# A change to a kernel

A Trainium2 kernel in Tile for eight cores. Each change is traced through the code before it is run; then its result is given, and at the end why.

## The reference

~~~python
import numpy as np
import jax
import jax.numpy as jnp
def _softmax(x, axis=-1):
    return jax.nn.softmax(x, axis=axis)
def _gelu(x):
    return jax.nn.gelu(x, approximate=True)
def _silu(x):
    return jax.nn.silu(x)
def _sigmoid(x):
    return jax.nn.sigmoid(x)
def _layernorm(x, axis=-1, eps=1e-05):
    m = jnp.mean(x, axis=axis, keepdims=True)
    v = jnp.var(x, axis=axis, keepdims=True)
    return (x - m) / jnp.sqrt(v + eps)
def _scatter_add(tgt, idx, src, axis=0):
    return tgt.at[idx].add(src)
def _segment_sum(src, seg, n):
    return jax.ops.segment_sum(src, seg, n)
kernel_name = 'mk_sandwich_d1_jaxref_r2_b403cd'
def setup_float32(seed: int=0):
    np.random.seed(seed)
    _w = jnp.asarray
    def _L0_attn_setup():
        import jax, jax.numpy as jnp
        import numpy as np
        H = 16
        W = 64
        NEG = -1000000000.0
        def _neighborhood(t, nb):
            tp = jnp.pad(t, ((0, 0), (W, W), (0, 0), (0, 0)))
            idx = jnp.arange(nb)[:, None] * W + jnp.arange(3 * W)[None, :]
            return tp[:, idx]
        key = jax.random.key(0)
        k0, k1, k2 = jax.random.split(key, 3)
        B, N, C = (2, 2048, 512)
        x = jax.random.normal(k0, (B, N, C), dtype=jnp.float32)
        w_qkv = jax.random.normal(k1, (C, 3 * C), dtype=jnp.float32) * 0.02
        w_out = jax.random.normal(k2, (C, C), dtype=jnp.float32) * 0.02
        b_out = jnp.zeros((C,), dtype=jnp.float32)
        return {'x': x, 'w_qkv': w_qkv, 'w_out': w_out, 'b_out': b_out}
    _L0_attn_in = _L0_attn_setup()
    def _L0_ffn_setup():
        import jax, jax.numpy as jnp
        import numpy as np
        B, N, D = (4, 1024, 512)
        SPARSITY = 0.01
        key = jax.random.key(0)
        k1, k2, k3 = jax.random.split(key, 3)
        x = jax.random.normal(k1, (B, N, D), dtype=jnp.float32)
        spatial = jax.random.normal(k2, (D, D), dtype=jnp.float32) * 0.02
        freq = jnp.fft.fft(spatial, axis=-1)
        k = int(D * SPARSITY)
        mag = jnp.abs(freq)
        kth = jax.lax.top_k(mag, k)[0][:, -1:]
        w_sparse = jnp.where(mag >= kth, freq, 0.0 + 0j)
        bias = jax.random.normal(k3, (D,), dtype=jnp.float32) * 0.01
        return {'x': x, 'w_freq_real': jnp.real(w_sparse).astype(jnp.float32), 'w_freq_imag': jnp.imag(w_sparse).astype(jnp.float32), 'bias': bias}
    _L0_ffn_in = _L0_ffn_setup()
    _d = {'L0_attn_x': _L0_attn_in['x'], 'L0_attn_w_qkv': _L0_attn_in['w_qkv'], 'L0_attn_w_out': _L0_attn_in['w_out'], 'L0_attn_b_out': _L0_attn_in['b_out'], 'L0_ffn_w_freq_real': _L0_ffn_in['w_freq_real'], 'L0_ffn_w_freq_imag': _L0_ffn_in['w_freq_imag'], 'L0_ffn_bias': _L0_ffn_in['bias']}
    _x0 = _d['L0_attn_x']
    _d['L0_attn_x'] = jax.random.normal(jax.random.fold_in(jax.random.key(0), 1), (2, 8192, 512), dtype=_x0.dtype)
    del _x0
    return _d
def reference_float32(L0_attn_x, L0_attn_w_qkv, L0_attn_w_out, L0_attn_b_out, L0_ffn_w_freq_real, L0_ffn_w_freq_imag, L0_ffn_bias):
    def _L0_attn_ref(x, w_qkv, w_out, b_out):
        import jax, jax.numpy as jnp
        import numpy as np
        H = 16
        W = 64
        NEG = -1000000000.0
        def _neighborhood(t, nb):
            tp = jnp.pad(t, ((0, 0), (W, W), (0, 0), (0, 0)))
            idx = jnp.arange(nb)[:, None] * W + jnp.arange(3 * W)[None, :]
            return tp[:, idx]
        B, N, C = x.shape
        Dh = C // H
        scale = Dh ** (-0.5)
        pad = W // 2
        nb = N // W
        qkv = (x @ w_qkv).reshape(B, N, 3, H, Dh)
        q, k, v = (qkv[:, :, 0], qkv[:, :, 1], qkv[:, :, 2])
        qb = q.reshape(B, nb, W, H, Dh)
        kn = _neighborhood(k, nb)
        vn = _neighborhood(v, nb)
        logits = jnp.einsum('bnqhd,bnkhd->bhnqk', qb, kn) * scale
        q_idx = jnp.arange(W)[:, None]
        k_idx = jnp.arange(3 * W)[None, :]
        rel = k_idx - W - q_idx
        win = (rel >= -pad) & (rel <= pad - 1)
        j_abs = jnp.arange(nb)[:, None, None] * W + (k_idx[None] - W)
        valid = win[None] & (j_abs >= 0) & (j_abs < N)
        logits = jnp.where(valid[None, None], logits, NEG)
        attn_local = jax.nn.softmax(logits, axis=-1)
        out_local = jnp.einsum('bhnqk,bnkhd->bnqhd', attn_local, vn).reshape(B, N, H, Dh)
        kg = k[:, ::W]
        vg = v[:, ::W]
        lg = jnp.einsum('bnhd,bghd->bhng', q, kg) * scale
        attn_g = jax.nn.softmax(lg, axis=-1)
        out_global = jnp.einsum('bhng,bghd->bnhd', attn_g, vg)
        out = (out_local + out_global).reshape(B, N, C)
        return out @ w_out + b_out
    def _L0_ffn_ref(x, w_freq_real, w_freq_imag, bias):
        import jax, jax.numpy as jnp
        import numpy as np
        B, N, D = (4, 1024, 512)
        SPARSITY = 0.01
        w = jax.lax.complex(w_freq_real, w_freq_imag)
        x_freq = jnp.fft.fft(x, axis=-1)
        y_freq = jnp.einsum('bnd,do->bno', x_freq, w)
        y = jnp.real(jnp.fft.ifft(y_freq, axis=-1))
        return y + bias
    x = L0_attn_x
    x = x + _layernorm(_L0_attn_ref(_layernorm(x, axis=-1), L0_attn_w_qkv, L0_attn_w_out, L0_attn_b_out), axis=-1)
    x = x + _layernorm(_L0_ffn_ref(_layernorm(x, axis=-1), L0_ffn_w_freq_real, L0_ffn_w_freq_imag, L0_ffn_bias), axis=-1)
    return x
_drawn_inputs = setup_float32
def setup_float32(seed=0):
    import zlib
    import numpy as np
    out = dict(_drawn_inputs(seed))
    spreads = {'L0_attn_b_out': (0.0, 0.1)}
    factors = {'L0_ffn_bias': 8.0}
    for name, (base, spread) in spreads.items():
        noise = np.random.default_rng([zlib.crc32(name.encode()), seed]).standard_normal(out[name].shape)
        drawn = base * np.exp(spread * noise) if base else spread * noise
        out[name] = jnp.asarray(drawn.astype(out[name].dtype))
    for name, factor in factors.items():
        out[name] = (out[name] * factor).astype(out[name].dtype)
    return out
def setup_inputs():
    return {k: jnp.asarray(v).astype(jnp.bfloat16) for k, v in setup_float32(0).items()}
def reference(**inputs):
    out = reference_float32(**{k: v.astype(jnp.float32) for k, v in inputs.items()})
    return jax.tree.map(lambda v: v.astype(jnp.bfloat16), out)
~~~

## The kernel

This version passes the check below.

~~~python
import math
import ml_dtypes
import numpy as np
import concourse.bass as bass
from concourse import mybir
F32 = mybir.dt.float32
BF16 = mybir.dt.bfloat16
ACT = mybir.ActivationFunctionType
ALU = mybir.AluOpType
NT = 2048
C = 512
H = 16
DH = 32
W = 64
EPS = 1e-5
SCALE = DH ** -0.5
def input_shard_spec():
    return {}
def _bf(a):
    return np.ascontiguousarray(np.asarray(a, np.float32)).astype(ml_dtypes.bfloat16)
def _constants(nc):
    n = np.arange(C)
    ang = 2.0 * np.pi * ((n[:, None] * n[None, :]) % C) / C
    cos, sin = np.cos(ang), np.sin(ang)
    cs = np.stack([cos.reshape(4, 128, C), (-sin).reshape(4, 128, C)], 0)
    cs = cs.transpose(2, 0, 1, 3)
    rows = []
    for r in range(8):
        cr, sr = cos[:, 64 * r:64 * r + 64], sin[:, 64 * r:64 * r + 64]
        a = np.concatenate([cr, -sr], 1).reshape(4, 128, 128)
        b = np.concatenate([sr, cr], 1).reshape(4, 128, 128)
        rows.append(np.stack([a, b], 0).transpose(2, 0, 1, 3))
    k, q = np.arange(128)[:, None], np.arange(64)[None, :]
    band = ((k - q >= 0) & (k - q <= 63)).astype(np.float32)
    edges = np.zeros((8, 128, 2, 64), np.float32)
    for r in range(8):
        first, last = band.copy(), band.copy()
        if r % 4 == 0:
            first[:32] = 0
        if r % 4 == 3:
            last[96:] = 0
        edges[r, :, 0], edges[r, :, 1] = first, last
    return dict(
        cs=nc.inline_tensor(_bf(cs), name="k_cs"),
        csr=nc.inline_tensor(_bf(np.stack(rows, 0)), name="k_csr"),
        band=nc.inline_tensor(_bf(band), name="k_band"),
        edges=nc.inline_tensor(_bf(edges), name="k_edges"),
        ident=nc.inline_tensor(_bf(np.eye(128)), name="k_ident"),
    )
def kernel(tc, ins, outs):
    nc = tc.nc
    con = _constants(nc)
    x = ins["L0_attn_x"][:, :, :].rearrange("b n c -> (b n) c")
    out = outs[0][:, :, :].rearrange("b n c -> (b n) c")
    groups = [list(range(8))]
    pid = nc.sync.partition_id()
    QN = 256
    NP = NT // QN
    on_dve = [False]
    def evac(out_ap, in_ap, act):
        if act and not on_dve[0]:
            nc.scalar.copy(out_ap, in_ap)
        else:
            nc.vector.tensor_copy(out_ap, in_ap)
    with (
        tc.sbuf_pool(name="const", bufs=1) as kp,
        tc.sbuf_pool(name="big", bufs=1) as big,
        tc.sbuf_pool(name="work", bufs=2) as wk,
        tc.sbuf_pool(name="ppool", bufs=2) as pp,
        tc.sbuf_pool(name="small", bufs=8) as sm,
        tc.tile_pool(name="dram", bufs=1, space=bass.MemoryType.DRAM) as dp,
        tc.psum_pool(name="ps_s", bufs=1) as ps_s,
        tc.psum_pool(name="ps_o", bufs=1) as ps_o,
        tc.psum_pool(name="ps_m", bufs=2) as ps_m,
    ):
        setup = tc.sbuf_pool(name="setup", bufs=1)
        su = setup.__enter__()
        row0 = pid * NT
        xs = {}
        def load_x(i, parts=1):
            t = wk.tile([128, 4, C], BF16, name="xin", bufs=2)
            n = 4 // parts
            for a in range(parts):
                nc.sync.dma_start(
                    out=t[:, n * a:n * a + n],
                    in_=x[bass.ds(row0 + 512 * i + 128 * n * a, 128 * n), :].rearrange("(t p) c -> p t c", p=128),
                )
            xs[i] = t
        wqkv = kp.tile([128, 4, 3 * C], BF16, name="wqkv")
        wv = ins["L0_attn_w_qkv"][:, :].rearrange("(k p) n -> p k n", p=128)
        ident = kp.tile([128, 128], BF16, name="ident")
        load_x(0, 4)
        xh = su.tile([64, C], BF16, name="xh")
        rl = 32 * ((pid * 511) // 8)
        rr = 32 * (((pid + 1) * 511 + 7) // 8)
        nc.sync.dma_start(out=xh[0:32, :], in_=x[bass.ds(rl, 32), :])
        nc.sync.dma_start(out=xh[32:64, :], in_=x[bass.ds(rr, 32), :])
        xg = su.tile([128, C], BF16, name="xg")
        xgv = x.rearrange("(g s) c -> g s c", s=W)
        nc.sync.dma_start(out=xg[:], in_=xgv[bass.ds((pid // 4) * 128, 128), 0, :])
        for a in (0, 2):
            nc.sync.dma_start(out=wqkv[:, :, C * a:C * a + C], in_=wv[:, :, C * a:C * a + C])
        nc.scalar.dma_start(out=ident[:], in_=con["ident"][:, :])
        nc.scalar.dma_start(out=wqkv[:, :, C:2 * C], in_=wv[:, :, C:2 * C])
        band = kp.tile([128, 64], BF16, name="band")
        nc.sync.dma_start(out=band[:], in_=con["band"][:, :])
        edges = kp.tile([128, 2, 64], BF16, name="edges")
        nc.sync.dma_start(out=edges[:], in_=con["edges"][bass.ds(pid, 1), :, :, :].rearrange("o p e q -> p (o e) q"))
        load_x(1, 2)
        csr = su.tile([128, 2, 4, 128], BF16, name="csr")
        nc.sync.dma_start(
            out=csr[:], in_=con["csr"][bass.ds(pid, 1), :, :, :, :].rearrange("o p a k n -> p (o a) k n")
        )
        wfr = su.tile([128, 2, 4, C], BF16, name="wfr")
        nc.sync.dma_start(
            out=wfr[:, 0], in_=ins["L0_ffn_w_freq_real"][:, :].rearrange("(k p) n -> p k n", p=128)
        )
        nc.sync.dma_start(
            out=wfr[:, 1], in_=ins["L0_ffn_w_freq_imag"][:, :].rearrange("(k p) n -> p k n", p=128)
        )
        cs = su.tile([128, 2, 4, C], BF16, name="cs")
        nc.sync.dma_start(out=cs[:], in_=con["cs"][:, :, :, :])
        wo_raw = su.tile([128, 4, C], BF16, name="wo_raw")
        nc.sync.dma_start(
            out=wo_raw[:], in_=ins["L0_attn_w_out"][:, :].rearrange("(k p) n -> p k n", p=128)
        )
        bo_raw = su.tile([128, C], BF16, name="bo_raw")
        nc.sync.dma_start(out=bo_raw[:], in_=ins["L0_attn_b_out"][None, :].to_broadcast([128, C]))
        bf_raw = su.tile([128, C], BF16, name="bf_raw")
        nc.sync.dma_start(out=bf_raw[:], in_=ins["L0_ffn_bias"][None, :].to_broadcast([128, C]))
        nhalf = kp.tile([128, 2], F32, name="nhalf")
        nc.gpsimd.memset(nhalf[:], -0.5)
        def rsqrt_eps(dst, src):
            n, w = src.shape[0], src.shape[1]
            nc.gpsimd.tensor_scalar(dst, src, EPS, None, op0=ALU.add)
            nc.gpsimd.tensor_tensor(dst, dst, nhalf[:n, :w], op=ALU.pow)
        warm = su.tile([128, 512], BF16, name="warm")
        masks = []
        def make_masks():
            for v in range(3):
                m = kp.tile([128, 4, 64], BF16, name=f"mask{v}")
                nc.vector.tensor_copy(m[:], band[:, None, :].to_broadcast([128, 4, 64]))
                if v == 0:
                    nc.vector.tensor_copy(m[:, 0], edges[:, 0])
                if v == 2:
                    nc.vector.tensor_copy(m[:, 3], edges[:, 1])
                masks.append(m)
        xc = big.tile([128, 16, C], BF16, name="xc")
        mv = big.tile([128, 16, 2], F32, name="mv")
        xnT = big.tile([128, 4, NT + 64], BF16, name="xnT")
        xgT = big.tile([128, 4, 128], BF16, name="xgT")
        xn_of = {}
        ln_rs, ln_mv = {}, {}
        def x_tile(key):
            return {"h": lambda: xh[:, :], "g": lambda: xg[:, :]}.get(key, lambda: xs[key // 4][:, key % 4])()
        def ln_stats(*keys):
            n = len(keys)
            rows = 64 if keys[0] == "h" else 128
            m = mv[:, keys[0]:keys[0] + n] if isinstance(keys[0], int) else sm.tile([128, 1, 2], F32, name="mvx")
            for a, key in enumerate(keys):
                st = sm.tile([128, 6], F32, name="st")
                nc.vector.bn_stats(st[:rows], x_tile(key))
                nc.vector.bn_aggr(m[:rows, a], st[:rows])
            rs = sm.tile([128, 2], F32, name="rs1")
            rsqrt_eps(rs[:rows, :n], m[:rows, :, 1])
            for a, key in enumerate(keys):
                ln_rs[key], ln_mv[key] = rs[:rows, a:a + 1], m[:rows, a, 0:1]
        def ln_apply(*keys):
            for key in keys:
                rs, m = ln_rs.pop(key), ln_mv.pop(key)
                xn = wk.tile([128, C], BF16, name="xn", bufs=4)
                rows = rs.shape[0]
                nc.vector.tensor_scalar(xn[:rows], x_tile(key), m, rs, op0=ALU.subtract, op1=ALU.mult)
                xn_of[key] = xn
        def ln_centre(*tiles):
            for i in tiles:
                nc.gpsimd.tensor_tensor(
                    xc[:, i], xs[i // 4][:, i % 4], mv[:, i, 0:1].to_broadcast([128, C]), op=ALU.subtract
                )
        def transposed(xn, rows):
            pt = ps_m.tile([128, 4, 128], BF16, name="mm")
            for k in range(4):
                nc.tensor.transpose(pt[:, k, :rows], xn[:rows, 128 * k:128 * k + 128], ident[:rows, :rows])
            return pt
        def ln_pe(i, act=True):
            pt = transposed(xn_of.pop(i), 128)
            evac(xnT[:, :, 32 + 128 * i:160 + 128 * i], pt[:], act)
        kT = big.tile([128, 4, NT + 64], BF16, name="kT")
        kgT = big.tile([128, 4, 128], BF16, name="kgT")
        v1 = big.tile([128, 17, H, DH + 1], BF16, name="v1")
        v2 = big.tile([128, 16, H, DH + 1], BF16, name="v2")
        vg = big.tile([128, H, DH + 1], BF16, name="vg")
        nc.gpsimd.memset(v1[:, :, :, DH:DH + 1], 1.0)
        nc.gpsimd.memset(vg[:, :, DH:DH + 1], 1.0)
        def proj_T(dst, src, col, act=True):
            n = dst.shape[-1]
            p = ps_m.tile([128, 512], F32, name="mm")
            for k in range(4):
                nc.tensor.matmul(
                    p[:, :n], lhsT=wqkv[:, k, col:col + 128], rhs=src[:, k, :], start=k == 0, stop=k == 3
                )
            evac(dst, p[:, :n], act)
        def proj_v(dst, src, rows, act=True):
            p = ps_m.tile([128, 512], F32, name="mm")
            for k in range(4):
                nc.tensor.matmul(
                    p[:rows], lhsT=src[:, k, :], rhs=wqkv[:, k, 2 * C:3 * C], start=k == 0, stop=k == 3
                )
            evac(dst, p[:rows].rearrange("p (h d) -> p h d", d=DH), act)
        qTs = {}
        def q_item(c, g, lo=0, hi=512):
            def fn():
                if c not in qTs:
                    qTs[c] = wk.tile([128, 4, 512], BF16, name="qT")
                proj_T(qTs[c][:, g, lo:hi], xnT[:, :, 512 * c + 32 + lo:512 * c + 32 + hi], 128 * g)
            return (1.05 * (hi - lo) / 512 + .05, fn)
        def k_item(lo, hi, g):
            def fn():
                proj_T(kT[:, g, lo:hi], xnT[:, :, lo:hi], C + 128 * g)
            return (1.05 * (hi - lo) / 512 + .05, fn)
        def kg_item(g):
            return (0.3, lambda: proj_T(kgT[:, g], xgT[:, :, :], C + 128 * g))
        def v_item(j):
            def fn():
                rows = 128 if j < 16 else 64
                proj_v(v1[:rows, j, :, 0:DH], xnT[:, :, 128 * j:128 * j + rows], rows)
            return (1.05, fn)
        def v2_item(p):
            def fn():
                lo, hi = 2 * p, 2 * p + 2
                nc.sync.dma_start(out=v2[0:64, lo:hi], in_=v1[64:128, lo:hi])
                nc.sync.dma_start(out=v2[64:128, lo:hi], in_=v1[0:64, lo + 1:hi + 1])
            return (0.0, fn)
        wo = kp.tile([128, 4, C], BF16, name="wo")
        bo = kp.tile([128, C], BF16, name="bo")
        bfb = kp.tile([128, C], BF16, name="bfb")
        def centered(dst, src):
            st = sm.tile([128, 6], F32, name="st")
            m = sm.tile([128, 2], F32, name="mvc")
            n = src.shape[0]
            nc.vector.bn_stats(st[:n], src)
            nc.vector.bn_aggr(m[:n], st[:n])
            nc.vector.tensor_scalar(dst, src, m[:n, 0:1], None, op0=ALU.subtract)
        ffm = kp.tile([128, 4, C], BF16, name="ffm")
        m_src = dp.tile([64, C], BF16, name="m_src")
        m_all = dp.tile([512, C], BF16, name="m_all")
        ab = su.tile([128, 4, 128], BF16, name="ab")
        def ab_item(o):
            def fn():
                p = ps_m.tile([128, 512], F32, name="mm")
                for a in range(2):
                    for k in range(4):
                        nc.tensor.matmul(
                            p[:, :128], lhsT=wfr[:, a, k, 128 * o:128 * o + 128], rhs=csr[:, a, k, :],
                            start=(a == 0 and k == 0), stop=(a == 1 and k == 3),
                        )
                nc.vector.tensor_scalar(ab[:, o], p[:, :128], 1.0 / C, None, op0=ALU.mult)
            return (0.6, fn)
        def m_fn():
            p = ps_m.tile([128, 512], F32, name="mm")
            for a in range(2):
                for o in range(4):
                    nc.tensor.matmul(
                        p[:64], lhsT=ab[:, o, 64 * a:64 * a + 64], rhs=cs[:, a, o, :],
                        start=(a == 0 and o == 0), stop=(a == 1 and o == 3),
                    )
            mr = su.tile([64, C], BF16, name="mr")
            centered(mr[:], p[:64])
            nc.sync.dma_start(out=m_src[:], in_=mr[:])
            with tc.collective(replica_groups=groups, shared_outs=[m_all[:]], sems=1) as cc:
                (recv,) = cc.sems
                inc = cc.remote_dma_broadcast_einops(
                    m_all[:].rearrange("a b -> (a b)"), m_src[:].rearrange("a b -> (a b)"),
                    remote_sem=recv, repeat="R c -> S (R c)",
                )
                cc.wait_inc(recv, inc, acquire=[m_all[:]])
            nc.sync.dma_start(out=ffm[:], in_=m_all[:].rearrange("(k p) n -> p k n", p=128))
        def weight_item(k):
            def fn():
                if k < 4:
                    centered(wo[:, k], wo_raw[:, k])
                else:
                    centered(bo[:], bo_raw[:])
                    centered(bfb[:], bf_raw[:])
            return (0.0, fn)
        onats, ps_of, o_of = {}, {}, {}
        def scores(u):
            p_, g = divmod(u, 4)
            q0 = QN * (p_ % 2)
            qT = qTs[p_ // 2]
            s = ps_s.tile([128, 4, 2, QN], F32, name="s")
            for b in range(4):
                for i in range(4):
                    k0 = QN * p_ + 64 * b
                    nc.tensor.matmul(
                        s[:, i, 0, 64 * b:64 * b + 64],
                        lhsT=kT[32 * i:32 * i + 32, g, k0:k0 + 128],
                        rhs=qT[32 * i:32 * i + 32, g, q0 + 64 * b:q0 + 64 * b + 64],
                        start=True, stop=True,
                    )
            for i in range(4):
                nc.tensor.matmul(
                    s[:, i, 1, :], lhsT=kgT[32 * i:32 * i + 32, g, :], rhs=qT[32 * i:32 * i + 32, g, q0:q0 + QN],
                    start=True, stop=True,
                )
            pl = pp.tile([128, 4, QN], BF16, name="pl")
            pg = pp.tile([128, 4, QN], BF16, name="pg")
            nc.scalar.activation(pl[:], s[:, :, 0, :], ACT.Exp, scale=SCALE)
            ps_of[u] = pl, pg
            return lambda: nc.scalar.activation(pg[:], s[:, :, 1, :], ACT.Exp, scale=SCALE)
        def mask(u):
            p_, pl = u // 4, ps_of[u][0]
            mk = masks[0 if p_ == 0 else 2 if p_ == NP - 1 else 1]
            nc.vector.tensor_tensor(
                pl[:].rearrange("p h (b q) -> p h b q", q=64),
                pl[:].rearrange("p h (b q) -> p h b q", q=64),
                mk[:, None, :, :].to_broadcast([128, 4, 4, 64]), op=ALU.mult,
            )
        def pv(u):
            p_, g = divmod(u, 4)
            pl, pg = ps_of.pop(u)
            if g == 0:
                onats[p_] = wk.tile([128, 2, H, DH], BF16, name="onat")
            o = ps_o.tile([128, 2, 512], F32, name="o")
            og = o[:, 1, 0:8 * (DH + 1)].rearrange("p (t h d) -> p t h d", t=2, d=DH + 1)
            ol = o[:, 0, 0:8 * (DH + 1)].rearrange("p (t h d) -> p t h d", t=2, d=DH + 1)
            for t in range(2):
                for i in range(4):
                    nc.tensor.matmul(
                        og[:, t, i, :], lhsT=pg[:, i, 128 * t:128 * t + 128], rhs=vg[:, 4 * g + i, :],
                        start=True, stop=True,
                    )
            for t in range(2):
                for i in range(4):
                    for e in range(2):
                        q0 = 128 * t + 64 * e
                        nc.tensor.matmul(
                            ol[64 * e:64 * e + 64, t, i, :], lhsT=pl[:, i, q0:q0 + 64],
                            rhs=(v1, v2)[e][:, 2 * p_ + t, 4 * g + i, :], start=True, stop=True,
                        )
            o_of[u] = o
        def normalise(u, add=None):
            p_, g = divmod(u, 4)
            o = o_of.pop(u)
            ov = o[:, :, 0:8 * (DH + 1)].rearrange("p k (a d) -> p k a d", d=DH + 1)
            r = sm.tile([128, 2, 8, 1], F32, name="r")
            nc.vector.reciprocal(r[:], ov[:, :, :, DH:DH + 1])
            on = wk.tile([128, 2, 8, DH], BF16, name="on")
            nc.vector.tensor_tensor(on[:], ov[:, :, :, 0:DH], r[:].to_broadcast([128, 2, 8, DH]), op=ALU.mult)
            (add or nc.gpsimd).tensor_tensor(
                onats[p_][:, :, 4 * g:4 * g + 4, :],
                on[:, 0].rearrange("p (t h) d -> p t h d", t=2),
                on[:, 1].rearrange("p (t h) d -> p t h d", t=2), op=ALU.add,
            )
        RC = C ** -0.5
        every, block = {}, []
        def open_block(p_):
            every.update({p_ + a: lp.tile([128, 8, 2 * C], BF16, name="every") for a in range(2)})
            block[:] = [tc.collective(
                replica_groups=groups, shared_outs=[every[p_][:], every[p_ + 1][:]], sems=4
            )]
            block.append(block[0].__enter__())
        class Tail:
            def __init__(self, p_, t0, n):
                self.p_, self.t0, self.n, self.i = p_, t0, n, 2 * p_ + t0
                self.xT = {}
            def pair(self, name):
                setattr(self, name, wk.tile([128, 2, C], BF16, name=name))
            def small(self, name):
                setattr(self, name, sm.tile([128, 2], F32, name=name))
            def y(self, a):
                t = self.t0 + a
                y = ps_m.tile([128, 512], F32, name="mm")
                for g in range(4):
                    nc.tensor.matmul(
                        y[:], lhsT=oTs[self.p_][:, g, 128 * t:128 * t + 128], rhs=wo[:, g, :],
                        start=g == 0, stop=g == 3,
                    )
                if a == 0:
                    self.pair("ysb")
                nc.vector.tensor_tensor(self.ysb[:, a], y[:], bo[:], op=ALU.add)
            def sumsq(self, src, acc):
                for a in range(self.n):
                    junk = wk.tile([128, C], BF16, name="junk")
                    nc.scalar.activation(
                        junk[:], getattr(self, src)[:, a], ACT.Square, scale=RC,
                        accum_out=getattr(self, acc)[:, a:a + 1],
                    )
            def y_sq(self):
                self.small("ss")
                self.sumsq("ysb", "ss")
            def y_rs(self):
                self.small("rsy")
                rsqrt_eps(self.rsy[:, :self.n], self.ss[:, :self.n])
            def x2(self):
                self.pair("x2c")
                for a in range(self.n):
                    nc.vector.scalar_tensor_tensor(
                        self.x2c[:, a], self.ysb[:, a], self.rsy[:, a:a + 1], xc[:, self.i + a],
                        op0=ALU.mult, op1=ALU.add,
                    )
            def x_sq(self):
                self.small("ss2")
                self.sumsq("x2c", "ss2")
            def x_rs(self):
                self.small("rs2")
                rsqrt_eps(self.rs2[:, :self.n], self.ss2[:, :self.n])
            def xm_(self):
                self.pair("xm")
                for a in range(self.n):
                    nc.gpsimd.tensor_tensor(
                        self.xm[:, a], self.x2c[:, a], mv[:, self.i + a, 0:1].to_broadcast([128, C]), op=ALU.add
                    )
            def xt(self, a):
                pt = transposed(self.x2c[:, a], 128)
                self.xT[a] = wk.tile([128, 4, 128], BF16, name="xT")
                evac(self.xT[a][:], pt[:], False)
            def u(self, a):
                u = ps_m.tile([128, 512], F32, name="mm")
                for k in range(4):
                    nc.tensor.matmul(u[:], lhsT=self.xT[a][:, k, :], rhs=ffm[:, k, :], start=k == 0, stop=k == 3)
                if a == 0:
                    self.pair("usb")
                nc.vector.scalar_tensor_tensor(
                    self.usb[:, a], u[:], self.rs2[:, a:a + 1], bfb[:], op0=ALU.mult, op1=ALU.add
                )
            def u_sq(self):
                self.small("ss3")
                self.sumsq("usb", "ss3")
            def u_rs(self):
                self.small("rz")
                rsqrt_eps(self.rz[:, :self.n], self.ss3[:, :self.n])
            def out(self):
                n, p_, i = self.n, self.p_, self.i
                mine = wk.tile([128, n, C], BF16, name=f"mine{n}", bufs=3 - n)
                for a in range(n):
                    nc.vector.scalar_tensor_tensor(
                        mine[:, a], self.usb[:, a], self.rz[:, a:a + 1], self.xm[:, a], op0=ALU.mult, op1=ALU.add
                    )
                o = C * self.t0
                cc = block[1]
                sem = cc.sems[i % 4]
                inc = cc.remote_dma_broadcast_einops(
                    every[p_][:, :, o:o + n * C], mine[:, :n].rearrange("p t c -> p (t c)"),
                    remote_sem=sem, repeat="R p f -> S p R f",
                )
                cc.wait_inc(sem, inc, acquire=[every[p_][:]])
                ov = out.rearrange("(r u p) c -> u p r c", r=8, p=128)
                for a in range(n):
                    nc.sync.dma_start(out=ov[i + a], in_=every[p_][:, :, o + C * a:o + C * a + C])
                if i % 4 + n == 4:
                    block[0].__exit__(None, None, None)
        oTs = {}
        def oT_fn(p_):
            oTs[p_] = wk.tile([128, 4, QN], BF16, name="oT")
            ov = onats[p_][:].rearrange("p t h d -> p t (h d)")
            pt = ps_m.tile([128, 4, QN], BF16, name="mm")
            for g in range(4):
                for t in range(2):
                    nc.tensor.transpose(
                        pt[:, g, 128 * t:128 * t + 128], ov[:, t, 128 * g:128 * g + 128], ident[:]
                    )
            evac(oTs[p_][:], pt[:], False)
        def ln_item(i):
            return (0.3, lambda: ln_pe(i), i)
        proj = []
        for g in range(1, 4):
            proj += [(g, k_item(0, 320, g)), (g, q_item(0, g, 0, 256)), (g, kg_item(g))]
        proj += [(4, ln_item(3)), (4, ln_item(4)), (4, v_item(3)), (4, v_item(4)), (4, v2_item(1))]
        for g in range(4):
            proj += [(4 + g, k_item(320, 576, g)), (4 + g, q_item(0, g, 256, 512))]
            proj += [(5 + g // 2, ab_item(g))]
        proj += [(7, (2.1, m_fn))]
        proj.sort(key=lambda e: e[0])
        for c in range(1, 4):
            s0 = 8 * c
            lo, hi = 512 * c + 64, 512 * c + 576
            t0 = 4 * c + 1
            last = [t0 + 2] if c == 3 else [t0 + 2, t0 + 3]
            proj += [(s0, ln_item(t0)), (s0, ln_item(t0 + 1))]
            proj += [(s0, v_item(t0)), (s0, v_item(t0 + 1)), (s0, v2_item(2 * c))]
            if c < 3:
                proj += [(s0, ln_item(i)) for i in last]
            mid = hi if c < 3 else lo + 256
            for g in range(4):
                proj += [(s0 + g, k_item(lo, mid, g)), (s0 + g, q_item(c, g, 0, 512 if c < 3 else 256))]
            if c == 3:
                proj += [(s0 + 4, ln_item(i)) for i in last]
            proj += [(s0 + 4, v_item(t0 + 2)), (s0 + 4, v_item(t0 + 3)), (s0 + 4, v2_item(2 * c + 1))]
            if c == 3:
                for g in range(4):
                    proj += [(s0 + 4 + g, k_item(mid, hi, g)), (s0 + 4 + g, q_item(c, g, 256, 512))]
        steps = 4 * NP
        pool, early, late, dve, act = ({s: [] for s in range(steps + 16)} for _ in range(5))
        for p_ in range(NP - 1):
            t, s = Tail(p_, 0, 2), 4 * p_ + 4
            short = p_ == NP - 2
            late[s + 1] += [(0.6, lambda p_=p_: oT_fn(p_))]
            early[s + 2] += [(1.05, lambda t=t: t.y(0)), (1.05, lambda t=t: t.y(1))]
            act[s + 2] += [t.y_sq]
            if short:
                act[s + 2] += [t.y_rs, t.x2, t.x_sq]
                pool[s + 3] += [t.x_rs, t.xm_]
                early[s + 3] += [(0.3, lambda t=t: t.xt(0)), (0.3, lambda t=t: t.xt(1))]
                late[s + 3] += [(1.05, lambda t=t: t.u(0)), (1.05, lambda t=t: t.u(1))]
                act[s + 3] += [t.u_sq, t.u_rs]
                continue
            pool[s + 3] += [t.y_rs]
            dve[s + 3] += [t.x2]
            act[s + 3] += [t.x_sq]
            pool[s + 4] += [t.x_rs, t.xm_]
            early[s + 4] += [(0.3, lambda t=t: t.xt(0)), (0.3, lambda t=t: t.xt(1))]
            early[s + 5] += [(1.05, lambda t=t: t.u(0)), (1.05, lambda t=t: t.u(1))]
            act[s + 5] += [t.u_sq]
            pool[s + 6] += [t.u_rs]
            dve[s + 6] += [t.out]
            if p_ % 2 == 0:
                pool[s + 6] += [lambda p_=p_: open_block(p_)]
        last_tail = t
        for k in range(5):
            dve[k + 1] += [lambda k=k: weight_item(k)[1]()]
        fixed = [sum(c for c, _ in early[s] + late[s]) for s in range(steps)]
        plan = {s: [] for s in range(steps)}
        ln_step = {}
        left = list(proj)
        for s in range(steps):
            rate = 0.0
            for d in range(s + 1, steps + 1):
                due = sum(it[0] for dl, it in left if dl <= d)
                rate = max(rate, (due + sum(fixed[s:d])) / (d - s))
            done = fixed[s]
            while left and (left[0][0] <= s + 1 or done + left[0][1][0] / 2 < rate):
                it = left.pop(0)[1]
                plan[s].append(it[:2])
                done += it[0]
                if len(it) == 3:
                    ln_step[it[2]] = s
        pairs = [(3, 4)] + [(i, i + 1) for i in range(5, 15, 2)] + [(15,)]
        for n, pair in enumerate(pairs):
            at = max(0, ln_step[pair[0]] - 3)
            if n >= 2:
                at = max(at, ln_step[pairs[n - 2][-1]])
            dve[at] += [lambda pair=pair: ln_stats(*pair)]
            dve[at + 1] += [lambda pair=pair: ln_apply(*pair)]
            pool[at + 2] += [lambda pair=pair: ln_centre(*pair)]
            if pair[-1] in (4, 8):
                pool[at + 2] += [lambda c=pair[-1] // 4 + 1: load_x(c)]
        E = mybir.EngineType
        late_pool, lp = tc.tile_pool(name="late", bufs=2, reuse_waits="tile"), None
        with tc.manual_schedule(engines={E.PE, E.Activation, E.DVE}):
            nc.vector.memset(warm[:], 0.0)
            pw = ps_m.tile([128, 512], F32, name="mm")
            for _ in range(14):
                nc.tensor.matmul(pw[:], lhsT=warm[:, 0:128], rhs=warm[:], start=True, stop=True)
            ln_stats(0)
            ln_stats(1)
            ln_apply(0)
            ln_pe(0, True)
            ln_stats(2)
            ln_apply(1)
            ln_pe(1, True)
            ln_stats("h")
            ln_apply(2)
            ln_pe(2, True)
            ln_stats("g")
            ln_apply("h")
            pt = transposed(xn_of.pop("h"), 64)
            nc.scalar.copy(xnT[:, :, 0:32], pt[:, :, 0:32])
            nc.scalar.copy(xnT[:, :, NT + 32:NT + 64], pt[:, :, 32:64])
            ln_apply("g")
            q_item(0, 0, 0, 256)[1]()
            make_masks()
            nc.vector.tensor_copy(xgT[:], transposed(xn_of.pop("g"), 128)[:])
            k_item(0, 320, 0)[1]()
            kg_item(0)[1]()
            ln_centre(0, 1, 2)
            for j in range(3):
                v_item(j)[1]()
            v2_item(0)[1]()
            proj_v(vg[:, :, 0:DH], xgT[:, :, :], 128, False)
            for s in range(steps):
                if s > 1:
                    normalise(s - 2)
                for fn in pool[s]:
                    fn()
                exp_g = scores(s)
                its = early[s] + plan[s] + late[s]
                acc, masked = 0.0, False
                for n, (cost, fn) in enumerate(its or [(0.0, lambda: None)]):
                    on_dve[0] = n == 0
                    fn()
                    acc += cost
                    on_dve[0] = False
                    if n == 0:
                        exp_g()
                    if not masked and (acc > 0.8 or n + 1 >= len(its)):
                        masked = True
                        mask(s)
                        for fn in dve[s]:
                            fn()
                for fn in act[s]:
                    fn()
                if s > 0:
                    pv(s - 1)
                if s == 8:
                    setup.__exit__(None, None, None)
                    lp = late_pool.__enter__()
            p_ = NP - 1
            ts = [Tail(p_, a, 1) for a in range(2)]
            normalise(steps - 2, nc.vector)
            pv(steps - 1)
            open_block(NP - 2)
            last_tail.out()
            oT = oTs[p_] = wk.tile([128, 4, QN], BF16, name="oT")
            ov = onats[p_][:].rearrange("p t h d -> p t (h d)")
            def o_transposed(gs):
                pt = ps_m.tile([128, 4, QN], BF16, name="mm")
                for g in gs:
                    for t in range(2):
                        nc.tensor.transpose(
                            pt[:, g, 128 * t:128 * t + 128], ov[:, t, 128 * g:128 * g + 128], ident[:]
                        )
                nc.vector.tensor_copy(oT[:, gs[0]:gs[-1] + 1], pt[:, gs[0]:gs[-1] + 1])
            o_transposed([0, 1, 2])
            normalise(steps - 1, nc.vector)
            yb = ps_s.tile([128, 4, 2, QN], F32, name="s")
            ys = [yb[:, a].rearrange("p k q -> p (k q)") for a in range(2)]
            for gs in ([0, 1, 2], [3]):
                if gs == [3]:
                    o_transposed(gs)
                for t in range(2):
                    for g in gs:
                        nc.tensor.matmul(
                            ys[t], lhsT=oT[:, g, 128 * t:128 * t + 128], rhs=wo[:, g, :],
                            start=g == 0, stop=g == 3,
                        )
            for t in range(2):
                ts[t].pair("ysb")
                nc.vector.tensor_tensor(ts[t].ysb[:, 0], ys[t], bo[:], op=ALU.add)
            for t in ts:
                t.y_sq()
                t.y_rs()
            for t in ts:
                t.x2()
            for t in ts:
                t.x_sq()
                t.x_rs()
            for t in ts:
                t.xt(0)
            for t in ts:
                t.xm_()
                t.u(0)
            for t in ts:
                t.u_sq()
                t.u_rs()
            for t in ts:
                t.out()
        late_pool.__exit__(None, None, None)
~~~

## The check

Each version is built for the chip and then run in the instruction-level simulator with its race detector on. The run must end, and the outputs must be finite and agree with the reference within bounds. A version can fail by a data race, a semaphore race, a deadlock, NaN or inf, wrong values, a read of memory that it has not written, or a refusal by the build. The simulator fills memory that was never written with NaN and refuses most reads of bytes that still belong to an earlier tile. Tile gives a tile its slot at its first write; tiles of one tag take their slots in the order in which the code first writes them, while other ready work may be reordered; a deadlock over slots is found when the kernel is built.

## Change 1, to the kernel above

~~~diff
--- before.py
+++ after.py
@@ -355,10 +355,8 @@
         RC = C ** -0.5
         every, block = {}, []
         def open_block(p_):
-            every.update({p_ + a: lp.tile([128, 8, 2 * C], BF16, name="every") for a in range(2)})
-            block[:] = [tc.collective(
-                replica_groups=groups, shared_outs=[every[p_][:], every[p_ + 1][:]], sems=4
-            )]
+            every[p_] = lp.tile([128, 8, 2 * C], BF16, name=f"every{p_ % 2}", bufs=1)
+            block[:] = [tc.collective(replica_groups=groups, shared_outs=[every[p_][:]], sems=2, stream=f"s{p_ % 2}")]
             block.append(block[0].__enter__())
         class Tail:
             def __init__(self, p_, t0, n):
@@ -439,7 +437,7 @@
                     )
                 o = C * self.t0
                 cc = block[1]
-                sem = cc.sems[i % 4]
+                sem = cc.sems[self.t0]
                 inc = cc.remote_dma_broadcast_einops(
                     every[p_][:, :, o:o + n * C], mine[:, :n].rearrange("p t c -> p (t c)"),
                     remote_sem=sem, repeat="R p f -> S p R f",
@@ -448,7 +446,7 @@
                 ov = out.rearrange("(r u p) c -> u p r c", r=8, p=128)
                 for a in range(n):
                     nc.sync.dma_start(out=ov[i + a], in_=every[p_][:, :, o + C * a:o + C * a + C])
-                if i % 4 + n == 4:
+                if self.t0 + n == 2:
                     block[0].__exit__(None, None, None)
         oTs = {}
         def oT_fn(p_):
@@ -499,11 +497,9 @@
             early[s + 2] += [(1.05, lambda t=t: t.y(0)), (1.05, lambda t=t: t.y(1))]
             act[s + 2] += [t.y_sq]
             if short:
-                act[s + 2] += [t.y_rs, t.x2, t.x_sq]
-                pool[s + 3] += [t.x_rs, t.xm_]
-                early[s + 3] += [(0.3, lambda t=t: t.xt(0)), (0.3, lambda t=t: t.xt(1))]
-                late[s + 3] += [(1.05, lambda t=t: t.u(0)), (1.05, lambda t=t: t.u(1))]
-                act[s + 3] += [t.u_sq, t.u_rs]
+                pool[s + 3] += [t.y_rs, lambda p_=p_: open_block(p_)]
+                dve[s + 3] += [t.x2]
+                act[s + 3] += [t.x_sq]
                 continue
             pool[s + 3] += [t.y_rs]
             dve[s + 3] += [t.x2]
@@ -514,8 +510,7 @@
             act[s + 5] += [t.u_sq]
             pool[s + 6] += [t.u_rs]
             dve[s + 6] += [t.out]
-            if p_ % 2 == 0:
-                pool[s + 6] += [lambda p_=p_: open_block(p_)]
+            pool[s + (5 if p_ == 0 else 3)] += [lambda p_=p_: open_block(p_)]
         last_tail = t
         for k in range(5):
             dve[k + 1] += [lambda k=k: weight_item(k)[1]()]
@@ -585,7 +580,7 @@
                     fn()
                 exp_g = scores(s)
                 its = early[s] + plan[s] + late[s]
-                acc, masked = 0.0, False
+                acc, masked = 0.0, 0
                 for n, (cost, fn) in enumerate(its or [(0.0, lambda: None)]):
                     on_dve[0] = n == 0
                     fn()
@@ -593,9 +588,12 @@
                     on_dve[0] = False
                     if n == 0:
                         exp_g()
-                    if not masked and (acc > 0.8 or n + 1 >= len(its)):
-                        masked = True
+                    end = n + 1 >= len(its)
+                    if masked < 1 and (acc > 0.8 or end):
+                        masked = 1
                         mask(s)
+                    if masked == 1 and (n >= len(early[s]) or end):
+                        masked = 2
                         for fn in dve[s]:
                             fn()
                 for fn in act[s]:
@@ -607,10 +605,6 @@
                     lp = late_pool.__enter__()
             p_ = NP - 1
             ts = [Tail(p_, a, 1) for a in range(2)]
-            normalise(steps - 2, nc.vector)
-            pv(steps - 1)
-            open_block(NP - 2)
-            last_tail.out()
             oT = oTs[p_] = wk.tile([128, 4, QN], BF16, name="oT")
             ov = onats[p_][:].rearrange("p t h d -> p t (h d)")
             def o_transposed(gs):
@@ -621,27 +615,40 @@
                             pt[:, g, 128 * t:128 * t + 128], ov[:, t, 128 * g:128 * g + 128], ident[:]
                         )
                 nc.vector.tensor_copy(oT[:, gs[0]:gs[-1] + 1], pt[:, gs[0]:gs[-1] + 1])
-            o_transposed([0, 1, 2])
-            normalise(steps - 1, nc.vector)
-            yb = ps_s.tile([128, 4, 2, QN], F32, name="s")
-            ys = [yb[:, a].rearrange("p k q -> p (k q)") for a in range(2)]
-            for gs in ([0, 1, 2], [3]):
-                if gs == [3]:
-                    o_transposed(gs)
+            def o_projected(gs):
                 for t in range(2):
                     for g in gs:
                         nc.tensor.matmul(
                             ys[t], lhsT=oT[:, g, 128 * t:128 * t + 128], rhs=wo[:, g, :],
                             start=g == 0, stop=g == 3,
                         )
+            normalise(steps - 2, nc.vector)
+            last_tail.x_rs()
+            last_tail.xt(0)
+            last_tail.xt(1)
+            pv(steps - 1)
+            o_transposed([0, 1, 2])
+            last_tail.u(0)
+            normalise(steps - 1, nc.vector)
+            last_tail.xm_()
+            yb = ps_s.tile([128, 4, 2, QN], F32, name="s")
+            ys = [yb[:, a].rearrange("p k q -> p (k q)") for a in range(2)]
+            o_projected([0, 1, 2])
+            o_transposed([3])
+            last_tail.u(1)
+            o_projected([3])
             for t in range(2):
                 ts[t].pair("ysb")
                 nc.vector.tensor_tensor(ts[t].ysb[:, 0], ys[t], bo[:], op=ALU.add)
+            last_tail.u_sq()
             for t in ts:
                 t.y_sq()
                 t.y_rs()
+            last_tail.u_rs()
             for t in ts:
                 t.x2()
+            last_tail.out()
+            open_block(NP - 1)
             for t in ts:
                 t.x_sq()
                 t.x_rs()
~~~

### Trace

1. The diff, hunk by hunk.
 - `open_block`: one `every{p_ % 2}` tile (`bufs=1`) per block, one collective per p_, `sems=2`, `stream=`.
 - `out`: semaphore is `cc.sems[self.t0]`.
 - `out`: block exit when `self.t0 + n == 2`.
 - Tail p_=6 (`short`): y_rs, open, x2, x_sq at step 31; the rest moves past the loop.
 - Opening: at `pool[s + 3]`, or `s + 5` for p_=0.
 - Loop: `masked` counts 0/1/2; `dve[s]` waits for the early items.
 - Ending: last tail interleaved with the final projection; `o_projected` new; `open_block(NP - 1)` after `last_tail.out()`.

2. Do blocks nest, or does an `out` find the wrong block? With s = 4p_+4, p_=0 opens at step 9 and runs `out` in `dve[10]`. p_=1 opens at pool 11, out at 14. p_=3 opens at 19, out at 22. p_=5 opens at 27, out at 30. p_=6 opens at pool 31, out after the loop; then `open_block(NP - 1)` follows. Each loop tail is (t0, n) = (0, 2), so 0+2==2 closes it. The two final tails give 0+1=1 and 1+1=2, so only the second closes. Block p_ is always shut before p_+1 opens, and `block[1]` is the right one each time.

3. Is `lp` set before the first open? It is entered at the end of step 8; the first open is step 9. The setup collective in `m_fn` has deadline 7, so it is planned by step 6, before `setup.__exit__`.

4. Space and slots of `every`. Each tile is 8·1024·2 = 16 KiB per partition. Two tags with one slot total 32 KiB, as two slots of one tag did. Tile p_+2 takes the slot of p_: p_=2 at step 15, when p_=0 issued its output DMAs at step 10. Could a peer write into a slot whose output DMA still reads? The tile is declared in `shared_outs` and its slot comes free only after the DMAs `out=ov[i + a]` that read it. How the builder carries that to peers for two named streams is not printed; the handling of `stream` is an unseen part. The code keeps same-parity blocks apart by a whole block of the other parity.

5. Semaphores: can one wait be met by another increment? Loop blocks use `sems[0]` once, with `wait_inc(sem, inc)` on that transfer. The last block uses `sems[0]` for t0=0 and `sems[1]` for t0=1. The index never exceeds 1 with `sems=2`. No semaphore serves two broadcast calls in one block, so the counts of two calls are not mixed on one semaphore. An unused `sems[1]` in loop blocks has no wait to starve.

6. Loop ordering: is `mask(s)` or `dve[s]` ever skipped or run twice? With empty `its`, n=0 and `n + 1 >= 0`, so `end` is true; both run once. With items, the last one forces `masked` to 1 and then 2 in the same trip. When early is empty the second test holds at once, as before.

7. Does the later `dve[s]` put `ln_apply` after its `ln_pe`? The early plan rate is about 3.3, so ln_item(3) lands in step 1 behind k, q, kg of g=3. Its stats run in `dve[0]` and its apply in `dve[1]`. In step 1 early is empty; acc is 0.71 after k and 1.28 after q, so mask and dve run at n=1, and ln_pe(3) comes at n=3. It closes for the tightest pair. Later pairs apply at about ln_step minus 2; the `pairs[n - 2]` clamp refers to tiles several steps back, so a delay within the step does no harm. The removed step-31 cost only alters the d=32 average, which does not govern the early steps.

8. Tail p_=6 in the loop. `early[30]` y writes ysb; `act[30]` y_sq fills ss; `pool[31]` y_rs reads ss and writes rsy; `dve[31]` x2 reads rsy and xc 12 and 13; `act[31]` x_sq follows x2. Afterwards `x_rs` writes rs2 before `u` reads it, `xm_` precedes `out`, and `u_sq`, `u_rs` precede `out`. Every attribute exists before use.

9. PSUM slots at the end, "mm" with two slots A and B: xt(0)→A, xt(1)→B, o_transposed 0..2→A, u(0)→B, o_transposed 3→A, u(1)→B, ts xt→A and B. The VectorE order is evac xt0, evac xt1, copy oT 0..2, u0, normalise(31), copy oT 3, u1. Each reuse waits only on a VectorE instruction earlier in that same order. u0 needs rs2, which depends on x_sq of step 31, issued before. `pv(31)` needs the single "o" slot, freed by `normalise(30)`, which precedes it. No cycle appears.

10. `o_projected` leaves groups open across o_transposed([3]) and u(1). `ys[0]` and `ys[1]` are 2·256·4 = 2 KiB, one bank each, in the `s` tile. The intervening writes go to the mm banks. The skill's PSUM page says a `first_mm` clears only its own bank and quadrants, so the sums survive. Group 3 arrives with start false and stop true. `ys` is assigned before the closure's first call, and the `s` tile of step 31 has been read by both Exp calls.

11. Data for the transposes: `ov = onats[7]` exists since pv(28). Groups 0..2 are written by normalise(28) to (30), all issued before o_transposed([0, 1, 2]); group 3 comes from normalise(31) before o_transposed([3]).

12. SBUF rotation, two slots each.
 - ysb: ts[1] takes p_=6's slot, last read by its x2 in step 31.
 - x2c: ts[1] takes p_=6's slot; its readers xt(0), xt(1), xm_, x_sq are all issued before the ts x2.
 - xm and usb: ts[1] needs `last_tail.out()`, which comes before ts xm_ and u.
 - xT: slots are read by last_tail.u(0) and u(1) before ts xt.
 All readers precede the reusing write in code, so slot waits cannot circle.

13. ScalarE and VectorE at the very end: last_tail.u_sq, ts y_sq on ScalarE; ts x2 then last_tail.out on VectorE, needing rsy and rz from GpSimd. `mine2` waits for p_=5's broadcast, issued at step 30 and dependent on peers that run the same order. The final opening takes `every1`, last read by p_=5's output DMAs. Nothing there depends on a later local instruction.

14. New operands: none; shapes, dtypes and engines of every moved call are unchanged, and no GpSimd call touches PSUM.

15. Weighing. No fault was met in schedule, slots, banks or values. The riskiest new access is the remote write into `every{p_ % 2}` for p_+2; the line closing it is `shared_outs=[every[p_][:]]` together with the output DMA's hold on the tile. The remaining doubt is the unprinted handling of `stream`. The forecast is a pass.

Verdict before the run: it passes the check (chance of passing: 80 in 100).

### Result

The version passed the check.

## Why change 1 passed

A near version gave wrong values:

~~~text
AssertionError: relative error 6.110826e-02 > 2e-2
assert 0.06110825679780213 < 0.02
~~~

From that version to this one:

~~~diff
--- before.py
+++ after.py
@@ -593,5 +593,5 @@
                         masked = 1
                         mask(s)
-                    if masked < 2 and (n >= len(early[s]) or end):
+                    if masked == 1 and (n >= len(early[s]) or end):
                         masked = 2
                         for fn in dve[s]:
~~~

The fragile place is the split of mask and `dve[s]` into two tests in the step loop. In step 0 `early[0]` is empty, and the plan begins with `k_item(0, 320, 1)` at cost 1.05·320/512 + .05 = 0.706, followed by at least a q and a kg item, all due at 1. At n=0, then, `acc > 0.8` and `end` are both false, while `n >= len(early[s])` is 0 >= 0, true.

In this version `masked == 1` refuses that trip. At n=1 acc is 1.281, `mask(0)` runs, and only then does `dve[0]`.

In the near version `masked < 2` lets n=0 in: `dve[0]` runs, masked becomes 2, and `masked < 1` can never hold again, so `mask(0)` is never issued. Step 1 starts with the 0.706 item of g=3 and loses its mask the same way. Those `pl` tiles keep all 128 keys of each block where the band leaves at most 64, so finite wrong attention reaches the output: relative error 6.110826e-02 against 2e-2. The message names no step; steps 0 and 1 follow from the code. The deciding rule is in the code: `mask(s)` must run once per step, and state 2 may be entered only from state 1.

On a chip. No chip run of this version is shown, and a pass in the simulator leaves that open.

The trace in hindsight. The forecast was right. Step 6 decided it by asking whether `mask(s)` is ever skipped, and step 7 supplied the numbers: 0.71 after k, 1.28 after q, mask and dve at n=1. Recounted, 0.706 and 1.281 hold; so do the rate (about 3.34), 16 KiB per `every` tile, 2 KiB per `ys`, and the steps of opens and outs. Step 6 did not spell out that `masked == 1` is what holds `dve[s]` back, and step 15 ranked the remote write above it. Step 4 left the handling of `stream` open, as unprinted; the result settles it for the simulator only. In step 7, "several steps back" for the clamp was not counted.

To carry over. When one flag that guarded two actions becomes a staged counter, test each stage with an empty early list and a cheap first item, and check that the second stage cannot be entered before the first has run.
